# A change to a kernel

A Trainium2 kernel in raw Bass. Each change is traced through the code before it is run; then its result is given, and at the end why.

## The inputs

From the reference program:

~~~python
kernel_name = 'mk_xattn_seq_d4_seqx_r8_bd66a8'
~~~

The reference program's inputs, by name, type and shape:

~~~text
x: float32 [2, 256, 256]
ctx_2048: float32 [2, 512, 256]
mask_BxS2_ik0: int32 [2, 512]
mask_BxS2_bf1: bool [2, 512]
L0_xattn_q_w: float32 [256, 256]
L0_xattn_q_b: float32 [256]
L0_xattn_kv_w: float32 [256, 512]
L0_xattn_kv_b: float32 [512]
L0_xattn_out_w: float32 [256, 256]
L0_xattn_out_b: float32 [256]
L0_xattn_postnorm_w: float32 [256]
L0_xattn_mlp_w1: float32 [256, 1024]
L0_xattn_mlp_b1: float32 [1024]
L0_xattn_mlp_w2: float32 [1024, 256]
L0_xattn_mlp_b2: float32 [256]
L1_xattn_ln1_scale: float32 [256]
L1_xattn_ln1_offset: float32 [256]
L1_xattn_wq1: float32 [256, 2048]
L1_xattn_bq1: float32 [2048]
L1_xattn_wk1: float32 [256, 2048]
L1_xattn_bk1: float32 [2048]
L1_xattn_wv1: float32 [256, 2048]
L1_xattn_bv1: float32 [2048]
L1_xattn_wo1: float32 [2048, 256]
L1_xattn_bo1: float32 [256]
L1_xattn_bias_k1: float32 [1, 1, 16, 128]
L1_xattn_bias_v1: float32 [1, 1, 16, 128]
L1_xattn_ln2_scale: float32 [256]
L1_xattn_ln2_offset: float32 [256]
L1_xattn_wq2: float32 [256, 2048]
L1_xattn_bq2: float32 [2048]
L1_xattn_wk2: float32 [256, 2048]
L1_xattn_bk2: float32 [2048]
L1_xattn_wv2: float32 [256, 2048]
L1_xattn_bv2: float32 [2048]
L1_xattn_wo2: float32 [2048, 256]
L1_xattn_bo2: float32 [256]
L1_xattn_bias_k2: float32 [1, 1, 16, 128]
L1_xattn_bias_v2: float32 [1, 1, 16, 128]
L1_xattn_ln_mlp_scale: float32 [256]
L1_xattn_ln_mlp_offset: float32 [256]
L1_xattn_w_fc1: float32 [256, 1024]
L1_xattn_b_fc1: float32 [1024]
L1_xattn_w_fc2: float32 [1024, 256]
L1_xattn_b_fc2: float32 [256]
L2_xattn_Wq: float32 [256, 256]
L2_xattn_Wk: float32 [256, 256]
L2_xattn_Wv: float32 [256, 256]
L2_xattn_Wo: float32 [256, 256]
L2_xattn_ln_gamma: float32 [256]
L2_xattn_ln_beta: float32 [256]
L2_xattn_gate: float32 [1]
L3_xattn_ln1_w: float32 [256]
L3_xattn_ln1_b: float32 [256]
L3_xattn_q_w: float32 [256, 256]
L3_xattn_q_b: float32 [256]
L3_xattn_k_w: float32 [256, 256]
L3_xattn_k_b: float32 [256]
L3_xattn_v_w: float32 [256, 256]
L3_xattn_v_b: float32 [256]
L3_xattn_cproj_w: float32 [256, 256]
L3_xattn_cproj_b: float32 [256]
L3_xattn_ln2_w: float32 [256]
L3_xattn_ln2_b: float32 [256]
L3_xattn_fc_w: float32 [256, 1024]
L3_xattn_fc_b: float32 [1024]
L3_xattn_proj_w: float32 [1024, 256]
L3_xattn_proj_b: float32 [256]
~~~

## The kernel

This version passes the check below. Parts that the changes do not touch are left out, as marked.

~~~python
from contextlib import ExitStack
import numpy as np
import concourse.bass as bass
from concourse import mybir
F32 = mybir.dt.float32
F32R = mybir.dt.float32r
I32 = mybir.dt.int32
U8 = mybir.dt.uint8
ALU = mybir.AluOpType
ACT = mybir.ActivationFunctionType
AX = mybir.AxisListType
P = 128
B = 2
Q = 256
S = 512
D = 256
KT = D // P
ROWS = B * Q
RT = ROWS // P
CT = B * S // P
H = 16
DN = D // H
DW = 128
# ... lines 24 to 28 left out
def raw(ap):
    return ap.bitcast(F32)
class Ring:
# ... lines 32 to 34 left out
        self.full = sem(f"{name}_full")
        self.hi_done = sem(f"{name}_hi_done")
        self.free = [sem(f"{name}_free{i}") for i in range(self.n)]
        self.regular = regular
    def bank(self, job):
        return self.banks[job % self.n]
    def wait_bank(self, pe, job, late=0):
        if self.regular or job >= self.n:
            pe.wait_ge(self.free[job % self.n], job // self.n + late)
    def wait_evacuated(self, engine, job, late=0):
        engine.wait_ge(self.free[job % self.n], job // self.n + 1 + late)
    def freed_by(self, job):
        return self.free[job % self.n]
def product3(nc, out, lhs, rhs, start, stop, loose=False):
    (lh, ll), (rh, rl) = lhs, rhs
    nc.tensor.matmul(out, lh, rh, start=start, stop=False, skip_group_check=loose)
    nc.tensor.matmul(out, lh, rl, start=False, stop=False, skip_group_check=loose)
    return nc.tensor.matmul(out, ll, rh, start=False, stop=stop, skip_group_check=loose)
def both(pair, index):
    return tuple(t[index] for t in pair)
class Chain:
    def __init__(self, engine, done):
        self.engine, self.done, self.count = engine, done, 0
    def __call__(self, instruction):
        self.count += 1
        instruction.then_inc(self.done, 1)
        self.engine.wait_ge(self.done, self.count)
def row_statistics(nc, link, rows, tiles, stats, moments, shifted, eps, centred):
    for t in range(tiles):
        last = nc.vector.bn_stats(stats[:, t, :], rows[:, t, :])
# ... lines 65 to 67 left out
        last = nc.vector.bn_aggr(moments[:, t, :], stats[:, t, :])
# ... lines 69 to 75 left out
class Phase:
# ... lines 77 to 86 left out
    def sb(self, name, shape, dt=F32):
        return self.ctx.enter_context(self.nc.sbuf_tensor(f"{self.name}_{name}", shape, dt))
    def hilo(self, name, shape):
        return self.sb(name + "_hi", shape, F32R), self.sb(name + "_lo", shape, F32R)
    def psum(self, n):
        return [self.ctx.enter_context(self.nc.psum_tensor(f"{self.name}_bank{i}", [P, 512], F32)) for i in range(n)]
    def sem(self, name):
        self.sems.append(self.nc.alloc_semaphore(f"{self.name}_{name}"))
        return self.sems[-1]
    def ring(self, banks, regular=False):
        return Ring(banks, self.sem, "ring", regular)
    def block(self):
        return self.ctx.enter_context(self.nc.Block())
def transpose_context(nc, io, keep):
    with Phase(nc, "prep") as ph:
        ctx_rows = ph.sb("ctx_rows", [P, CT, D])
        ring = ph.ring(ph.psum(4))
        loaded, cleared, ident_ready = ph.sem("loaded"), ph.sem("cleared"), ph.sem("ident_ready")
        block = ph.block()
        jobs = [(keep["ctxT"], ctx_rows, kt, 4 * g) for kt in range(KT) for g in range(CT // 4)]
        jobs += [(keep["latT"], keep["x"], kt, 0) for kt in range(KT)]
        @block.sync
        def _(sp):
            sp.dma_start(ctx_rows[:, :, :], io["ctx_2048"].rearrange("b (t p) d -> p (b t) d", p=P)).then_inc(loaded, 16)
            sp.dma_start(keep["x"][:, :, :], io["x"].rearrange("b (t p) d -> p (b t) d", p=P)).then_inc(loaded, 16)
        @block.gpsimd
        def _(pool):
            nc.gpsimd.memset(keep["ident"][:, :], 0.0).then_inc(cleared, 1)
            pool.wait_ge(cleared, 1)
            nc.gpsimd.affine_select(out=keep["ident"][:, :], in_=keep["ident"][:, :], compare_op=ALU.not_equal, fill=1.0,
                                    base=0, pattern=[[-1, P]], channel_multiplier=1).then_inc(ident_ready, 1)
        @block.tensor
        def _(pe):
            pe.wait_ge(loaded, 32)
            pe.wait_ge(ident_ready, 1)
            for job, (_, rows, kt, t0) in enumerate(jobs):
                ring.wait_bank(pe, job)
                for t in range(4):
                    last = nc.tensor.transpose(ring.bank(job)[:, t * P:(t + 1) * P],
                                               rows[:, t0 + t, kt * P:(kt + 1) * P], keep["ident"][:, :])
                last.then_inc(ring.full, 1)
        @block.scalar
        def _(act):
            for job, (to, _, kt, t0) in enumerate(jobs):
                act.wait_ge(ring.full, job + 1)
                nc.scalar.copy(to[0][:, kt, t0 * P:t0 * P + 512], ring.bank(job)[:, :]).then_inc(ring.hi_done, 1)
        @block.vector
        def _(dve):
            for job, (to, _, kt, t0) in enumerate(jobs):
                dve.wait_ge(ring.hi_done, job + 1)
                nc.vector.tensor_tensor(to[1][:, kt, t0 * P:t0 * P + 512], ring.bank(job)[:, :],
                                        raw(to[0][:, kt, t0 * P:t0 * P + 512]), ALU.subtract).then_inc(ring.freed_by(job), 1)
def narrow_attention(nc, io, keep, cfg):
    name, nk, queries, sources = cfg["name"], cfg["nk"], cfg["queries"], cfg["keys"]
    nkt = nk // P
    extra = nk - S
    quads = H // 4
    units = B * quads
    OCTETS = B * KT
    with Phase(nc, name) as ph:
        w_qkv = ph.sb("w_qkv", [P, 2, 3, 512], F32R)
        w_out = ph.sb("w_out", [P, 2, 2, 512], F32R)
        bias = ph.sb("bias", [P, 8])
        out_bias = ph.sb("out_bias", [P, D])
        gate = ph.sb("gate", [P, 1])
        mask_row = ph.sb("mask_row", [1, B, nk], F32R)
        q_parts = ph.sb("q_parts", [P, 2, KT, ROWS], F32R)
        qT = [q_parts[:, part, :, :] for part in range(2)]
        kT = ph.hilo("kT", [P, KT, B * nk])
# ... lines 156 to 162 left out
        TSLOTS = 5
        probsT = ph.sb("probsT", [P, TSLOTS, 2 * nkt * P])
        flat = probsT[:, :, :].rearrange("p s n -> p (s n)")
        stage = flat[:, 0:5 * 512].rearrange("p (i n) -> p i n", i=5)
        if cfg["bias_values"]:
# ... lines 168 to 170 left out
            spread = ph.sb("spread", [P, 2, H, H])
            wide_loaded, spread_clear, spread_ready = ph.sem("wide_loaded"), ph.sem("spread_clear"), ph.sem("spread_ready")
        mask_raw = flat[0:1, 5 * 512:5 * 512 + B * S].bitcast(cfg["mask_dtype"])[:, 0:B * S]
        neg_max, row_sum, inverse = (ph.sb(n, [P, small_slots]) for n in ("neg_max", "row_sum", "inverse"))
        attended = [ph.sb("attended_hi", [P, quads, ROWS], F32R), q_parts[:, :, :, :].rearrange("p s k n -> p (s k) n")]
        slot_width = -(-nk // 512) * 512
        score_banks = score_slots * slot_width // 512
        banks = ph.psum(8 - score_banks)
        scores = ph.ctx.enter_context(nc.psum_tensor(f"{name}_scores", [P, score_slots, slot_width], F32))
        ring = ph.ring(banks)
# ... lines 181 to 202 stand in the diff
        HEADS = units * 4
        def key_source(part, kt, b, c0, n):
            src, per = (sources[0], S) if c0 < S else (sources[1], extra)
            at = b * per + (c0 if c0 < S else c0 - S)
            return src[part][:, kt, at:at + n]
# ... lines 208 to 211 left out
        for t in range(HEADS):
            if product_before(t) is not None:
# ... lines 214 to 216 left out
        def slot_scores(m):
            return scores[:, m % score_slots, 0:nk]
        job_of = {what: u0 + i for i, what in enumerate(order)}
        o0 = u0 + len(order)
        by_act = lambda g, c: (c + (g if tj % 2 else 0)) % 2 == 0
# ... lines 222 to 230 stand in the diff
                    sp.dma_start(out_bias[:, :], io[cfg["out_bias"]].partition_broadcast(P)).then_inc(small_loaded, 16)
            if cfg["bias_values"]:
# ... lines 233 to 253 stand in the diff
                for a in range(2):
                    for c, (kp, qp) in enumerate(((0, 0), (0, 1), (1, 0))):
                        row = 64 * a + 16 * c
                        for to, of, at, n in ((k_stack[r][row:row + 16, :, :], k_dram[kp], b * nk, nk),
                                              (q_stack[r][row:row + 16, a:8:2, :], q_dram[qp], b * Q, Q)):
                            heads = of[kt * P:(kt + 1) * P, at:at + n].rearrange("(t a r) n -> a r t n", a=2, r=DN)[a]
                            sp.dma_start(raw(to), heads).then_inc(stack_loaded[r], 16)
                    row = 64 * a + 48
                    sp.dma_start(raw(k_stack[r][row:row + 1, :, :]),
                                 mask_dram[0:1, b:b + 1, :].broadcast_to([1, 4, nk])).then_inc(stack_loaded[r], 16)
        stack_dmas = 14
# ... lines 265 to 275 stand in the diff
                    nc.gpsimd.memset(raw(q_stack[r][64 * a + 32:64 * a + 64, a:8:2, :]), 1.0).then_inc(cleared[r], 1)
                pool.wait_ge(cleared[r], 2)
                if r:
                    pool.wait_ge(ring.full, u0)
                nc.gpsimd.memset(raw(k_stack[r][:, :, :]), 0.0).then_inc(cleared[r], 1)
            for m in range(2 * HEADS):
                slot, small = m % probs_slots, m % small_slots
                if m % 2 == 0:
                    pool.wait_ge(exp_done, m + 2)
                    nc.gpsimd.tensor_tensor(inverse[:, small:small + 2], row_sum[:, small:small + 2],
                                            minus_one[:, 0:2], ALU.pow).then_inc(inverse_done, 1)
                    pool.wait_ge(inverse_done, m // 2 + 1)
                nc.gpsimd.tensor_scalar(probs[:, slot, :], probs[:, slot, :], inverse[:, small:small + 1], 1.0,
# ... lines 289 to 308 stand in the diff
                pe.wait_ge(w_lo, 3)
                ring.wait_bank(pe, job)
                for t in range(2):
                    for kt in range(KT):
                        last = product3(nc, ring.bank(job)[:, t * D:(t + 1) * D],
                                        [key_source(part, kt, b, (t0 + t) * P, P) for part in range(2)],
                                        [t_[:, kt, :] for t_ in wv], kt == 0, kt == KT - 1)
                last.then_inc(ring.full, 1)
            if cfg["bias_values"]:
# ... lines 318 to 323 left out
                last.then_inc(ring.full, 1)
            def transpose_head(g):
                pe.wait_ge(normed, 2 * g + 2)
                for c in range(tj):
# ... lines 328 to 333 left out
                    last.then_inc(ring.full, 1)
            def product_v(unit):
# ... lines 336 to 338 left out
                for back in range(ring.n):
                    ring.wait_evacuated(pe, unit_copies(unit)[-1 - back])
                for kt in range(nkt):
                    for j in range(4):
                        g = 4 * unit + j
                        moving = probsT[:, g % TSLOTS, :].rearrange("p (t k n) -> p t k n", t=2, k=nkt)[:, :, kt, :]
                        last = nc.tensor.matmul(ring.bank(job)[32 * j:32 * j + 32, 0:Q],
                                                v[:, b * nkt + kt, 32 * (4 * quad + j):32 * (4 * quad + j) + 32],
                                                moving, start=kt == 0, stop=kt == nkt - 1)
                last.then_inc(ring.full, 1)
            for g in range(HEADS + LAG):
# ... lines 350 to 363 left out
                if t >= 0:
                    if product_before(t) is not None:
# ... lines 366 to 369 left out
            pe.wait_ge(w_lo, 5)
            for t in range(RT):
                job = o0 + t
                ring.wait_bank(pe, job)
                for quad in range(quads):
# ... lines 375 to 400 stand in the diff
                for t in range(2):
                    last = nc.scalar.copy(v[:, b * nkt + t0 + t, :].rearrange("p (h d) -> p h d", h=H)[:, :, 0:DN],
                                          ring.bank(job)[:, t * D:(t + 1) * D].rearrange("p (h d) -> p h d", h=H))
                last.then_inc(ring.freed_by(job), 1)
            if cfg["bias_values"]:
                act.wait_ge(ring.full, m0 + 1)
                nc.scalar.copy(keep["bias_values"][:, :, :].rearrange("h i n -> h (i n)"),
                               ring.bank(m0)[0:H, 0:2 * D]).then_inc(ring.freed_by(m0), 1)
            def evacuate(t):
                if product_before(t) is not None:
                    high_v(product_before(t))
                for c in range(tj):
                    if by_act(t, c):
                        job = job_of["T", t, c]
                        act.wait_ge(ring.full, job + 1)
                        nc.scalar.copy(probsT[:, t % TSLOTS, c * 512:(c + 1) * 512],
                                       ring.bank(job)[:, :]).then_inc(ring.freed_by(job), 1)
            def high_v(unit):
                job = job_of["V", unit, 0]
                b, quad = divmod(unit, quads)
                act.wait_ge(ring.full, job + 1)
                nc.scalar.activation(attended[0][:, quad, b * Q:(b + 1) * Q], ring.bank(job)[:, 0:Q], ACT.Identity,
                                     bias=bias[:, 4 + quad:5 + quad]).then_inc(ring.hi_done, 1)
            for g in range(HEADS + LAG):
                if g < HEADS:
                    for m in (2 * g, 2 * g + 1):
                        small = m % small_slots
                        act.wait_ge(max_done, m + 1)
                        if m >= probs_slots:
                            act.wait_ge(ring.full, job_of["T", (m - probs_slots) // 2, tj - 1] + 1)
                        nc.scalar.activation(probs[:, m % probs_slots, :], slot_scores(m), ACT.Exp,
                                             bias=neg_max[:, small:small + 1],
                                             accum_out=row_sum[:, small:small + 1]).then_inc(exp_done, 1)
                if g >= LAG:
                    evacuate(g - LAG)
            high_v(units - 1)
# ... lines 437 to 447 stand in the diff
            nc.vector.tensor_scalar(mask_row[0:1, :, 0:S], mask_raw[0:1, :].rearrange("o (b s) -> o b s", b=B), 0.0, MASKED,
                                    ALU.is_equal, ALU.mult).then_inc(mask_ready, 1)
            dve.wait_ge(bias_ready, 1)
            def low(job, nth, out, col, n):
# ... lines 452 to 461 stand in the diff
                for i in range(2):
                    last = nc.vector.tensor_tensor(spread[:, i, :, :].rearrange("p a b -> p (a b)")[:, 0:H * H:H + 1],
                                                   wide_cols[:, i, 3, :], wide_cols[:, i, 2, :], ALU.subtract)
                last.then_inc(spread_ready, 1)
# ... lines 466 to 473 stand in the diff
                    for m in (2 * g, 2 * g + 1):
                        small = m % small_slots
                        dve.wait_ge(scores_full, m + 1)
                        nc.vector.tensor_reduce(neg_max[:, small:small + 1], slot_scores(m), AX.X, ALU.max,
                                                negate=True).then_inc(max_done, 1)
                if t >= 0:
                    if product_before(t) is not None:
                        low_v(product_before(t))
                    for c in range(tj):
                        if not by_act(t, c):
                            job = job_of["T", t, c]
                            dve.wait_ge(ring.full, job + 1)
                            nc.vector.tensor_copy(probsT[:, t % TSLOTS, c * 512:(c + 1) * 512],
                                                  ring.bank(job)[:, :]).then_inc(ring.freed_by(job), 1)
# ... lines 488 to 494 left out
            for t in range(RT):
                job = o0 + t
                rows = (keep["x"] if cfg["in_place"] else keep["sum"])[:, t, :]
                dve.wait_ge(ring.full, job + 1)
                nc.vector.scalar_tensor_tensor(rows, ring.bank(job)[:, 0:D], gate[:, 0:1] if cfg["gated"] else 1.0, rows,
                                               ALU.mult, ALU.add).then_inc(ring.freed_by(job), 1)
def normalised_rows(nc, io, keep, name, lnp, out, eps, context=False):
    with Phase(nc, name) as ph:
        parts = NormParts(ph, lnp, CT if context else RT)
        rows = ph.sb("ctx_rows", [P, CT, D]) if context else keep["x"]
        rows_loaded = ph.sem("rows_loaded")
        ring = ph.ring(ph.psum(4))
        block = ph.block()
        @block.sync
        def _(sp):
            parts.load(sp, io)
            if context:
                sp.dma_start(rows[:, :, :], io["ctx_2048"].rearrange("b (t p) d -> p (b t) d", p=P)).then_inc(rows_loaded, 16)
        @block.gpsimd
        def _(pool):
            parts.root(nc, pool)
        @block.tensor
        def _(pe):
            parts.transpose(nc, pe, ring, keep)
        @block.scalar
        def _(act):
            parts.scale(nc, act, ring)
        @block.vector
        def _(dve):
            link = Chain(dve, parts.dve_done)
            if context:
                dve.wait_ge(rows_loaded, 16)
            parts.normalise(nc, dve, link, rows, eps, True)
            parts.split(nc, dve, link, ring, out)
# ... lines 529 to 534 stand in the diff
        self.shifted, self.power, self.rstd = ph.sb("shifted", [P, tiles]), ph.sb("power", [P, tiles]), ph.sb("rstd", [P, tiles])
        self.scale_shift = ph.sb("scale_shift", [P, 4])
# ... lines 537 to 571 stand in the diff
    def split(self, nc, dve, link, ring, out):
        for job, (kt, t0) in enumerate(self.jobs, self.first):
            hi, lo, whole = (t[:, kt, t0 * P:t0 * P + 512] for t in (*out, self.whole))
            dve.wait_ge(ring.hi_done, job + 1)
            link(nc.vector.tensor_copy(hi, whole))
            nc.vector.tensor_tensor(lo, whole, raw(hi), ALU.subtract).then_inc(ring.freed_by(job), 1)
def mlp(nc, io, keep, cfg):
    with Phase(nc, cfg["name"]) as ph:
        parts = NormParts(ph, cfg["lnp"])
        stage = ph.sb("stage", [P, 8, 512])
# ... lines 582 to 584 left out
        hT = ph.hilo("hT", [P, KT, ROWS])
# ... lines 586 to 588 left out
        ring = ph.ring(ph.psum(4))
        loaded = [ph.sem(f"loaded{i}") for i in range(4)]
        small_loaded, w_hi, w_lo = ph.sem("small_loaded"), ph.sem("w_hi"), ph.sem("w_lo")
        stored = keep["stored"]
        block = ph.block()
        w1 = [t[:, 0:4, :].rearrange("p (k s) n -> p k (s n)", k=KT) for t in w]
        w2 = [t[:, 4:8, :].rearrange("p s (g n) -> p (s g) n", g=2) for t in w]
        rows = keep[cfg["rows"]]
# ... lines 597 to 599 left out
        def _(sp):
            parts.load(sp, io)
            for i in range(4):
                sp.dma_start(stage[:, 2 * i:2 * i + 2, :], io[cfg["w"]][:, 2 * i:2 * i + 2, :]).then_inc(loaded[i], 16)
            sp.dma_start(b1[:, :], io[cfg["b1"]]).then_inc(small_loaded, 16)
            sp.dma_start(b2[:, :], io[cfg["b2"]].partition_broadcast(P)).then_inc(small_loaded, 16)
            if fold:
                fold.load(sp, io)
            if cfg["out"] is not None:
                for t in range(RT):
                    ring.wait_evacuated(sp, down0 + t)
                    sp.dma_start(io["out"].rearrange("b (t p) d -> p (b t) d", p=P)[:, t, :], keep["x"][:, t, :]).then_inc(stored, 16)
                sp.wait_ge(stored, 16 * RT)
        @block.gpsimd
        def _(pool):
            parts.root(nc, pool)
            if fold:
                fold.multiply(nc, pool)
        @block.tensor
        def _(pe):
            parts.transpose(nc, pe, ring, keep)
            for m in range(FT):
                job = up0 + m
                if m == 0:
                    ring.wait_evacuated(pe, 0)
                    ring.wait_evacuated(pe, 1)
                pe.wait_ge(w_lo, 4)
                ring.wait_bank(pe, job)
                for kt in range(KT):
                    last = product3(nc, ring.bank(job)[:, :], [t[:, kt, m * P:(m + 1) * P] for t in w1],
                                    [t[:, kt, :] for t in hT], kt == 0, kt == KT - 1)
                last.then_inc(ring.full, 1)
            pe.wait_ge(w_lo, 8)
            for t in range(RT):
                job = down0 + t
                ring.wait_bank(pe, job)
                for f in range(FT):
                    if t == 0:
                        ring.wait_evacuated(pe, up0 + f)
                    last = product3(nc, ring.bank(job)[:, 0:D], [x[:, f, t * P:(t + 1) * P] for x in hidden],
                                    [x[:, f, :] for x in w2], f == 0, f == FT - 1)
                last.then_inc(ring.full, 1)
        @block.scalar
        def _(act):
            for i in range(8):
                act.wait_ge(loaded[i // 2], 16)
                nc.scalar.copy(w[0][:, i, :], stage[:, i, :]).then_inc(w_hi, 1)
            parts.scale(nc, act, ring)
            act.wait_ge(small_loaded, 32)
            for m in range(FT):
                job = up0 + m
                act.wait_ge(ring.full, job + 1)
                if m >= 2:
                    ring.wait_evacuated(act, job - 2)
                nc.scalar.activation(activated[:, m % 2, :], ring.bank(job)[:, :], cfg["gelu"],
                                     bias=b1[:, m:m + 1]).then_inc(ring.hi_done, 1)
        @block.vector
        def _(dve):
            link = Chain(dve, parts.dve_done)
# ... lines 659 to 681 left out
class BiasKeyFold:
    def __init__(self, ph):
        self.wq = [ph.sb(f"fold_wq{i}", [P, KT, H * DW]) for i in range(2)]
        self.bias_k = [ph.sb(f"fold_bias_k{i}", [P, H * DW]) for i in range(2)]
        self.loaded = [ph.sem(f"fold_loaded{i}") for i in range(2)]
        self.multiplied = ph.sem("fold_multiplied")
    def load(self, sp, io):
        for i in range(2):
            sp.dma_start(self.bias_k[i][:, :], io[f"L1_bias_k{i + 1}"].partition_broadcast(P)).then_inc(self.loaded[i], 16)
            sp.dma_start(self.wq[i][:, :, :], io[f"L1_wq{i + 1}"].rearrange("(k p) n -> p k n", p=P)).then_inc(self.loaded[i], 16)
# ... lines 692 to 703 left out
def wide_attention(nc, io, keep, cfg):
# ... lines 705 to 707 left out
    scale = float(DW) ** -0.5
    PROJ = [("q", 0), ("q", 1), ("k", 0, 0), ("k", 0, 1), ("k", 1, 0), ("k", 1, 1)] + [("v", t) for t in range(0, CT, 2)]
    SHARES = [PROJ[0:3], PROJ[3:6], PROJ[6:8], PROJ[8:10]]
    FIRST = PROJ[2:]
    with Phase(nc, name) as ph:
        stage = [ph.sb(f"stage{j}", [P, 2048]) for j in range(2)]
# ... lines 714 to 720 left out
        out_bias = ph.sb("out_bias", [P, D])
# ... lines 722 to 728 left out
        parts = NormParts(ph, f"L1_ln{i}p", first=len(FIRST))
# ... lines 730 to 733 left out
        ring = ph.ring(banks)
        loaded, small_loaded = [ph.sem(f"loaded{j}") for j in range(2)], ph.sem("small_loaded")
        pool_done, w_ready, wo_ready = ph.sem("pool_done"), ph.sem("w_ready"), ph.sem("wo_ready")
        cols_scaled, out_done, scores_full = ph.sem("cols_scaled"), ph.sem("out_done"), ph.sem("scores_full")
        max_done, exp_done, normed, dve_done = ph.sem("max_done"), ph.sem("exp_done"), ph.sem("normed"), ph.sem("dve_done")
# ... lines 739 to 741 left out
        block = ph.block()
# ... lines 743 to 745 left out
        for item in FIRST + ["norm0", "norm1", "bias_scores"] + PROJ[0:2]:
# ... lines 747 to 767 left out
        def _(sp):
            for c in FIRST_ORDER:
                sp.dma_start(stage[0][:, c * 512:(c + 1) * 512],
                             io[f"L1_w{i}"][0][:, c * 512:(c + 1) * 512]).then_inc(first_loaded[c], 16)
                if c == 1:
                    parts.load(sp, io)
                    sp.dma_start(cols[:, :, :], io[f"L1_cols{i}"]).then_inc(small_loaded, 16)
                    sp.dma_start(bk[:, :], io[f"L1_bk{i}"]).then_inc(small_loaded, 16)
                    sp.dma_start(out_bias[:, :], io[f"L1_bo{i}"].partition_broadcast(P)).then_inc(small_loaded, 16)
            for p in range(1, PAIRS):
                if p == 2:
                    sp.wait_ge(first_lo, 3)
                if p >= 2:
                    sp.wait_ge(wo_ready, p - 1)
                sp.dma_start(stage[p % 2][:, :], io[f"L1_w{i}"][p]).then_inc(loaded[p % 2], 16)
        @block.gpsimd
        def _(pool):
            link = Chain(pool, pool_done)
            nc.gpsimd.memset(ones[:, :], 1.0).then_inc(ones_set, 1)
            parts.root(nc, pool)
            for p in range(PAIRS):
# ... lines 789 to 801 left out
                part = stage[j][:, 1536:2048]
# ... lines 803 to 806 left out
        def _(pe):
            def project(p, item):
                j, job = p % 2, job_of[p, item]
                wq, wk, wv = ([t[:, c * 512:(c + 1) * 512].rearrange("p (k n) -> p k n", k=KT) for t in w[j]] for c in range(3))
# ... lines 811 to 826 left out
            def score(g):
# ... lines 828 to 830 left out
                for qt in range(2):
                    at = b * Q + qt * P
# ... lines 833 to 908 left out
                last = nc.tensor.transpose(ring.bank(job)[0:H, t * P:(t + 1) * P], bias_probs[:, t, :], keep["ident"][:, :])
# ... lines 910 to 912 left out
                last = nc.tensor.matmul(sums[:, t, :], bias_probsT[:, t * P:(t + 1) * P], keep["bias_values"][:, i - 1, :],
                                        start=False, stop=True, skip_group_check=True)
# ... lines 915 to 927 left out
        def _(act):
# ... lines 929 to 971 left out
        def _(dve):
            link = Chain(dve, dve_done)
            highs = [0]
            def low(job, out, column, n=512):
                highs[0] += 1
                dve.wait_ge(ring.hi_done, highs[0])
                source = ring.bank(job)[:, 0:n]
                if column is None:
                    nc.vector.tensor_tensor(out[1], source, raw(out[0]), ALU.subtract).then_inc(ring.freed_by(job), 1)
                else:
                    nc.vector.scalar_tensor_tensor(out[1], source, column, raw(out[0]), ALU.add,
                                                   ALU.subtract).then_inc(ring.freed_by(job), 1)
            def low_weights(n, c):
                dve.wait_ge(first_hi, n)
                part = np.s_[:, c * 512:(c + 1) * 512]
                nc.vector.scalar_tensor_tensor(w[0][1][part], stage[0][part], 1.0 if c else scale, raw(w[0][0][part]),
                                               ALU.mult, ALU.subtract).then_inc(first_lo, 1)
            norm_link = Chain(dve, parts.dve_done)
# ... lines 990 to 994 left out
            nc.vector.tensor_scalar(cols[:, 0, :], cols[:, 0, :], scale, None, ALU.mult).then_inc(cols_scaled, 1)
            dve.wait_ge(cols_scaled, 1)
            dve.wait_ge(ones_set, 1)
            dve.wait_ge(parts.normed_ready, 1)
# ... lines 999 to 1007 left out
            dve.wait_ge(ring.hi_done, highs[0])
# ... lines 1009 to 1013 left out
            for g in range(LAST + 2):
# ... lines 1015 to 1027 left out
                if g <= LAST:
# ... lines 1029 to 1032 left out
                    for qt in range(2):
                        nc.vector.tensor_scalar(probs[:, s, qt, :], probs[:, s, qt, :], inverse[:, qt:qt + 1], None,
                                                ALU.mult).then_inc(normed, 1)
# ... lines 1036 to 1044 left out
def program(nc, io):
    with ExitStack() as ctx:
        def sb(name, shape, dt=F32):
            return ctx.enter_context(nc.sbuf_tensor(name, shape, dt))
        keep = {"x": sb("x_rows", [P, RT, D]), "sum": sb("sum_rows", [P, RT, D]), "ident": sb("ident", [P, P]),
                "bias_scores": sb("bias_scores", [P, RT, H]), "neg_bias_scores": sb("neg_bias_scores", [P, RT, H]),
                "bias_values": sb("bias_values", [H, 2, D]), "folded": sb("folded", [P, 2, KT, H])}
        for name, n in (("ctxT", B * S), ("latT", ROWS)):
            keep[name] = sb(name + "_hi", [P, KT, n], F32R), sb(name + "_lo", [P, KT, n], F32R)
        keep["stored"] = ctx.enter_context(nc.semaphore("stored"))
        keep["hT"] = keep["latT"]
# ... lines 1056 to 1062 stand in the diff
            cfg = dict(name=f"L1a{i}", index=i)
# ... lines 1064 to 1103 stand in the diff
    a = {name: np.asarray(value) for name, value in inputs.items()}
    def tiles(w):
        return w.reshape(-1, P, w.shape[1]).transpose(1, 0, 2)
    def columns(vector):
        return vector.reshape(-1, P).T
    def padded_heads(w):
        out = np.zeros((H, 32, w.shape[1]), w.dtype)
        out[:, 0:DN] = w.reshape(H, DN, -1)
        return out.reshape(H * 32, -1)
    def narrow(q, k, v, o):
        return np.concatenate([tiles(w).reshape(P, -1, 512) for w in (q, k, v, padded_heads(o))], axis=1)
# ... lines 1115 to 1142 left out
    for n in (1, 2):
        wq, wk, wv, wo = (a[f"L1_xattn_w{m}{n}"] for m in "qkvo")
# ... lines 1145 to 1151 left out
    arrays, io = {}, {}
    for name, value in t.items():
        arrays[f"in_{name}"] = np.ascontiguousarray(value)
        io[name] = nc.dram_tensor(f"in_{name}", value.shape, mybir.dt.from_np(value.dtype), kind="ExternalInput").ap()
    io["out"] = nc.dram_tensor("out_x", (B, Q, D), F32, kind="ExternalOutput").ap()
# ... lines 1157 to 1159 left out
~~~

## The check

Each version is built for the chip and then run in the instruction-level simulator with its race detector on. The run must end, and the outputs must be finite and agree with the reference within bounds. A version can fail by a data race, a semaphore race, a deadlock, NaN or inf, wrong values, a read of memory that it has not written, or a refusal by the build. The simulator fills memory that was never written with NaN and refuses most reads of bytes that still belong to an earlier tile.

## Change 1, to the kernel above

~~~diff
--- before.py
+++ after.py
@@ -181,22 +181,25 @@
         q_dram = nc.dram_tensor(f"{name}_q_dram", [2, D, ROWS], F32).ap()
         k_dram = nc.dram_tensor(f"{name}_k_dram", [2, D, B * nk], F32).ap()
         mask_dram = nc.dram_tensor(f"{name}_mask_dram", [1, B, nk], F32).ap()
-        written = [ph.sem(f"written{i}") for i in range(KT)]
+        written = [ph.sem(f"written{o}") for o in range(OCTETS)]
         loaded, small_loaded = [ph.sem(f"loaded{i}") for i in range(5)], ph.sem("small_loaded")
-        q_scaled, w_hi, w_lo = ph.sem("q_scaled"), ph.sem("w_hi"), ph.sem("w_lo")
+        w_hi, w_lo = ph.sem("w_hi"), ph.sem("w_lo")
         zeroed, padded, cleared, mask_ready, gate_ready, resid_ready = ph.sem("zeroed"), ph.sem("padded"), [ph.sem(f"cleared{i}") for i in range(2)], ph.sem("mask_ready"), ph.sem("gate_ready"), ph.sem("resid_ready")
         stack_loaded = [ph.sem(f"stack_loaded{i}") for i in range(2)]
         scores_full, max_done, exp_done = ph.sem("scores_full"), ph.sem("max_done"), ph.sem("exp_done")
         inverse_done, normed, dve_done, bias_ready = ph.sem("inverse_done"), ph.sem("normed"), ph.sem("dve_done"), ph.sem("bias_ready")
         block = ph.block()
+        WEIGHTS = (1, 0, 2, 3, 4)
         w = [[w_qkv[:, part, i, :] if i < 3 else w_out[:, part, i - 3, :] for i in range(5)] for part in range(2)]
         wq, wk, wv = ([w[part][i].rearrange("p (k n) -> p k n", k=KT) for part in range(2)] for i in range(3))
         wo = [w_out[:, part, :, :].rearrange("p s (g n) -> p (s g) n", g=2) for part in range(2)]
-        q_jobs = [(mt,) for mt in range(KT)]
-        k_jobs = [(mt, b, c0, n) for mt in range(KT) for b in range(B) for c0, n in ([(0, S)] + ([(S, extra)] if extra else []))]
+        key_jobs = {(mt, b): [("k", mt, b, c0, n) for c0, n in ([(0, S)] + ([(S, extra)] if extra else []))]
+                    for mt in range(KT) for b in range(B)}
+        front = key_jobs[0, 0] + key_jobs[1, 0] + (key_jobs[0, 1] if cfg["rows"] else [])
+        parts = NormParts(ph, cfg["lnp"], first=len(front)) if cfg["rows"] else None
+        front += (["rows"] * KT if parts else []) + [("q", 0), ("q", 1)] + ([] if parts else key_jobs[0, 1]) + key_jobs[1, 1]
         v_jobs = [(b, 2 * i) for b in range(B) for i in range(nkt // 2)]
-        k0 = len(q_jobs)
-        v0 = k0 + len(k_jobs)
+        v0 = len(front)
         m0 = v0 + len(v_jobs)
         u0 = m0 + (1 if cfg["bias_values"] else 0)
         tj = 2 * nkt // 4
@@ -222,9 +225,11 @@
         unit_copies = lambda unit: [job_of["T", 4 * unit + j, c] for j in range(4) for c in range(tj)]
         @block.sync
         def _(sp):
-            for i in range(5):
+            for i in WEIGHTS:
                 sp.dma_start(stage[:, i, :], io[cfg["w"]][:, i, :]).then_inc(loaded[i], 16)
-                if i == 0:
+                if i == WEIGHTS[0]:
+                    if parts:
+                        parts.load(sp, io)
                     sp.dma_start(bias[:, :], io[cfg["bias"]]).then_inc(small_loaded, 16)
                     sp.dma_start(mask_raw[:, :], io[cfg["mask"]]).then_inc(small_loaded, 16)
                     sp.dma_start(gate[:, :], io[cfg["gate"]].partition_broadcast(P)).then_inc(small_loaded, 16)
@@ -233,21 +238,23 @@
                 for i in range(2):
                     sp.dma_start(wide_cols[:, i, :, :], io[f"L1_cols{i + 1}"]).then_inc(wide_loaded, 16)
                     sp.dma_start(wide_wo[i], io[f"L1_wo{i + 1}"].rearrange("(h p) n -> p h n", p=P)).then_inc(wide_loaded, 16)
-            for kt in range(KT):
-                ring.wait_evacuated(sp, kt)
-                k_last = k0 + (kt + 1) * len(k_jobs) // KT - 1
-                ring.wait_evacuated(sp, k_last)
+            def write(o):
+                b, kt = divmod(o, KT)
+                ring.wait_evacuated(sp, max(front.index(("q", kt)), front.index(key_jobs[kt, b][-1])))
+                rows = slice(kt * P, (kt + 1) * P)
                 for part in range(2):
-                    rows = slice(kt * P, (kt + 1) * P)
-                    sp.dma_start(q_dram[part, rows, :], raw(qT[part][:, kt, :])).then_inc(written[kt], 16)
-                    sp.dma_start(k_dram[part, rows, :], raw(kT[part][:, kt, :])).then_inc(written[kt], 16)
-                if kt == 0:
+                    for of, at, n, to in ((qT[part][:, kt, :], b * Q, Q, q_dram), (kT[part][:, kt, :], b * nk, nk, k_dram)):
+                        sp.dma_start(to[part, rows, at:at + n], raw(of[:, at:at + n])).then_inc(written[o], 16)
+                if o == 0:
                     sp.wait_ge(mask_ready, 1)
-                    sp.dma_start(mask_dram, raw(mask_row[:, :, :])).then_inc(written[kt], 16)
+                    sp.dma_start(mask_dram, raw(mask_row[:, :, :])).then_inc(written[o], 16)
             for o in range(OCTETS):
                 b, kt, r = o // KT, o % KT, o % 2
-                if b == 0:
-                    sp.wait_ge(written[kt], 64 if kt else 80)
+                if o < 3:
+                    write(o)
+                if o == 2:
+                    write(3)
+                sp.wait_ge(written[o], 64 if o else 80)
                 sp.wait_ge(cleared[r], 3)
                 if o >= 2:
                     sp.wait_ge(scores_full, 16 * (o - 1))
@@ -265,11 +272,14 @@
         @block.gpsimd
         def _(pool):
             nc.gpsimd.memset(minus_one[:, :], -1.0)
-            nc.gpsimd.memset(raw(mask_row[:, :, :]), 0.0)
-            nc.gpsimd.memset(v[:, :, :], 0.0).then_inc(padded, 1)
-            if cfg["bias_values"]:
-                nc.gpsimd.memset(spread[:, :, :, :], 0.0).then_inc(spread_clear, 1)
+            nc.gpsimd.memset(raw(mask_row[:, :, :]), 0.0).then_inc(padded, 1)
             for r in range(2):
+                if r:
+                    nc.gpsimd.memset(v[:, :, :], 0.0).then_inc(padded, 1)
+                    if parts:
+                        parts.root(nc, pool)
+                    if cfg["bias_values"]:
+                        nc.gpsimd.memset(spread[:, :, :, :], 0.0).then_inc(spread_clear, 1)
                 nc.gpsimd.memset(raw(q_stack[r][:, :, :]), 0.0).then_inc(zeroed, 1)
                 pool.wait_ge(zeroed, r + 1)
                 for a in range(2):
@@ -289,20 +299,24 @@
                                         ALU.mult, ALU.mult).then_inc(normed, 1)
         @block.tensor
         def _(pe):
-            for job, (mt,) in enumerate(q_jobs):
-                pe.wait_ge(w_lo, 1)
+            for job, item in enumerate(front):
+                if item == "rows":
+                    if job == parts.first:
+                        parts.transpose(nc, pe, ring, keep)
+                    continue
                 ring.wait_bank(pe, job)
+                kind, mt = item[0:2]
+                pe.wait_ge(w_lo, 2 if kind == "q" else 1)
+                if kind == "q" and parts:
+                    for back in range(KT):
+                        ring.wait_evacuated(pe, parts.first + back)
                 for kt in range(KT):
-                    last = product3(nc, ring.bank(job)[:, :], [t[:, kt, mt * P:(mt + 1) * P] for t in wq],
-                                    [t[:, kt, :] for t in queries], kt == 0, kt == KT - 1)
-                last.then_inc(ring.full, 1)
-            for i, (mt, b, c0, n) in enumerate(k_jobs):
-                job = k0 + i
-                pe.wait_ge(w_lo, 2)
-                ring.wait_bank(pe, job)
-                for kt in range(KT):
-                    last = product3(nc, ring.bank(job)[:, 0:n], [t[:, kt, mt * P:(mt + 1) * P] for t in wk],
-                                    [key_source(part, kt, b, c0, n) for part in range(2)], kt == 0, kt == KT - 1)
+                    if kind == "q":
+                        out, moving, weight = ring.bank(job)[:, :], [t[:, kt, :] for t in queries], wq
+                    else:
+                        b, c0, n = item[2:]
+                        out, moving, weight = ring.bank(job)[:, 0:n], [key_source(part, kt, b, c0, n) for part in range(2)], wk
+                    last = product3(nc, out, [t[:, kt, mt * P:(mt + 1) * P] for t in weight], moving, kt == 0, kt == KT - 1)
                 last.then_inc(ring.full, 1)
             for i, (b, t0) in enumerate(v_jobs):
                 job = v0 + i
@@ -375,26 +389,30 @@
                     last = product3(nc, ring.bank(job)[:, 0:D], [x[:, quad, t * P:(t + 1) * P] for x in attended],
                                     [x[:, quad, :] for x in wo], quad == 0, quad == quads - 1)
                 last.then_inc(ring.full, 1)
+        def projected(item):
+            if item[0] == "q":
+                return [t[:, item[1], :] for t in qT], ROWS, item[1]
+            kind, mt, b, c0, n = item
+            return [t[:, mt, b * nk + c0:b * nk + c0 + n] for t in kT], n, 2 + mt
         @block.scalar
         def _(act):
-            act.wait_ge(q_scaled, 1)
-            for i in range(5):
+            for i in WEIGHTS:
                 act.wait_ge(loaded[i], 16)
-                nc.scalar.copy(w[0][i], stage[:, i, :]).then_inc(w_hi, 1)
+                nc.scalar.mul(w[0][i], stage[:, i, :], 1.0 if i else cfg["scale"]).then_inc(w_hi, 1)
             act.wait_ge(small_loaded, 64)
             if cfg["gated"]:
                 nc.scalar.activation(gate[:, :], gate[:, :], ACT.Tanh).then_inc(gate_ready, 1)
             act.wait_ge(bias_ready, 1)
-            for job in range(len(q_jobs)):
+            for job, item in enumerate(front):
+                if item == "rows":
+                    if job == parts.first:
+                        parts.scale(nc, act, ring)
+                    continue
+                out, n, column = projected(item)
                 act.wait_ge(ring.full, job + 1)
-                nc.scalar.activation(qT[0][:, job, :], ring.bank(job)[:, :], ACT.Identity,
-                                     bias=bias[:, job:job + 1]).then_inc(ring.hi_done, 1)
-            for i, (mt, b, c0, n) in enumerate(k_jobs):
-                job = k0 + i
-                act.wait_ge(ring.full, job + 1)
-                nc.scalar.activation(kT[0][:, mt, b * nk + c0:b * nk + c0 + n], ring.bank(job)[:, 0:n], ACT.Identity,
-                                     bias=bias[:, 2 + mt:3 + mt]).then_inc(ring.hi_done, 1)
-            act.wait_ge(padded, 1)
+                nc.scalar.activation(out[0], ring.bank(job)[:, 0:n], ACT.Identity,
+                                     bias=bias[:, column:column + 1]).then_inc(ring.hi_done, 1)
+            act.wait_ge(padded, 2)
             for i, (b, t0) in enumerate(v_jobs):
                 job = v0 + i
                 act.wait_ge(ring.full, job + 1)
@@ -437,11 +455,15 @@
         @block.vector
         def _(dve):
             link = Chain(dve, dve_done)
-            dve.wait_ge(loaded[0], 16)
-            nc.vector.tensor_scalar(stage[:, 0, :], stage[:, 0, :], cfg["scale"], None, ALU.mult).then_inc(q_scaled, 1)
-            for i in range(5):
-                dve.wait_ge(w_hi, i + 1)
-                nc.vector.tensor_tensor(w[1][i], stage[:, i, :], raw(w[0][i]), ALU.subtract).then_inc(w_lo, 1)
+            if parts:
+                norm_link = Chain(dve, parts.dve_done)
+                parts.statistics(nc, norm_link, keep["x"], 1e-5, True)
+            for n, i in enumerate(WEIGHTS):
+                dve.wait_ge(w_hi, n + 1)
+                nc.vector.scalar_tensor_tensor(w[1][i], stage[:, i, :], 1.0 if i else cfg["scale"], raw(w[0][i]),
+                                               ALU.mult, ALU.subtract).then_inc(w_lo, 1)
+                if n == 1 and parts:
+                    parts.apply(nc, dve, keep["x"], True)
             dve.wait_ge(small_loaded, 64)
             dve.wait_ge(padded, 1)
             nc.vector.tensor_scalar(bias[:, 0:2], bias[:, 0:2], cfg["scale"], None, ALU.mult).then_inc(bias_ready, 1)
@@ -452,10 +474,13 @@
                 dve.wait_ge(ring.hi_done, nth + 1)
                 nc.vector.scalar_tensor_tensor(out[1], ring.bank(job)[:, 0:n], bias[:, col:col + 1], raw(out[0]),
                                                ALU.add, ALU.subtract).then_inc(ring.freed_by(job), 1)
-            for job in range(len(q_jobs)):
-                low(job, job, [t[:, job, :] for t in qT], job, 512)
-            for i, (mt, b, c0, n) in enumerate(k_jobs):
-                low(k0 + i, k0 + i, [t[:, mt, b * nk + c0:b * nk + c0 + n] for t in kT], 2 + mt, n)
+            for job, item in enumerate(front):
+                if item == "rows":
+                    if job == parts.first:
+                        parts.split(nc, dve, norm_link, ring, queries)
+                    continue
+                out, n, column = projected(item)
+                low(job, job, out, column, n)
             if cfg["bias_values"]:
                 dve.wait_ge(wide_loaded, 64)
                 dve.wait_ge(spread_clear, 1)
@@ -466,8 +491,8 @@
             def low_v(unit):
                 b, quad = divmod(unit, quads)
                 low(job_of["V", unit, 0], v0 + unit, [t[:, quad, b * Q:(b + 1) * Q] for t in attended], 4 + quad, Q)
-            dve.wait_ge(written[0], 80)
-            dve.wait_ge(written[1], 64)
+            for o in range(OCTETS):
+                dve.wait_ge(written[o], 64 if o else 80)
             for g in range(HEADS + LAG):
                 t = g - LAG
                 if g < HEADS:
@@ -529,6 +554,12 @@
 class NormParts:
     def __init__(self, ph, lnp, tiles=RT, first=0):
         self.lnp, self.tiles, self.first = lnp, tiles, first
+        self.jobs = [(kt, 4 * g) for kt in range(KT) for g in range(tiles // 4)]
+        self.plain = lnp is None
+        if self.plain:
+            self.whole = ph.sb("whole", [P, KT, tiles * P])
+            self.dve_done = ph.sem("norm_step")
+            return
         self.normed = ph.sb("normed", [P, tiles, D])
         self.whole = ph.sb("whole", [P, KT, tiles * P])
         self.stats, self.moments = ph.sb("stats", [P, tiles, 6]), ph.sb("moments", [P, tiles, 2])
@@ -537,35 +568,52 @@
         self.cols_loaded, self.power_set = ph.sem("cols_loaded"), ph.sem("power_set")
         self.shifted_ready, self.rstd_ready, self.normed_ready = ph.sem("shifted_ready"), ph.sem("rstd_ready"), ph.sem("normed_ready")
         self.dve_done = ph.sem("norm_step")
-        self.jobs = [(kt, 4 * g) for kt in range(KT) for g in range(tiles // 4)]
     def load(self, sp, io):
+        if self.plain:
+            return
         sp.dma_start(self.scale_shift[:, :], io[self.lnp]).then_inc(self.cols_loaded, 16)
     def root(self, nc, pool):
+        if self.plain:
+            return
         nc.gpsimd.memset(self.power[:, :], -0.5).then_inc(self.power_set, 1)
         pool.wait_ge(self.power_set, 1)
         pool.wait_ge(self.shifted_ready, 1)
         nc.gpsimd.tensor_tensor(self.rstd[:, :], self.shifted[:, :], self.power[:, :], ALU.pow).then_inc(self.rstd_ready, 1)
-    def normalise(self, nc, dve, link, rows, eps, centred):
+    def statistics(self, nc, link, rows, eps, centred):
+        if self.plain:
+            return
         row_statistics(nc, link, rows, self.tiles, self.stats, self.moments, self.shifted, eps,
                        centred).then_inc(self.shifted_ready, 1)
+    def apply(self, nc, dve, rows, centred):
+        if self.plain:
+            return
         dve.wait_ge(self.rstd_ready, 1)
         for t in range(self.tiles):
             mean = self.moments[:, t, 0:1] if centred else 0.0
             last = nc.vector.tensor_scalar(self.normed[:, t, :], rows[:, t, :], mean, self.rstd[:, t:t + 1],
                                            ALU.subtract, ALU.mult)
         last.then_inc(self.normed_ready, 1)
+    def normalise(self, nc, dve, link, rows, eps, centred):
+        self.statistics(nc, link, rows, eps, centred)
+        self.apply(nc, dve, rows, centred)
     def transpose(self, nc, pe, ring, keep):
-        pe.wait_ge(self.normed_ready, 1)
+        if not self.plain:
+            pe.wait_ge(self.normed_ready, 1)
+        rows = keep["x"] if self.plain else self.normed
         for job, (kt, t0) in enumerate(self.jobs, self.first):
             ring.wait_bank(pe, job)
             for t in range(4):
                 last = nc.tensor.transpose(ring.bank(job)[:, t * P:(t + 1) * P],
-                                           self.normed[:, t0 + t, kt * P:(kt + 1) * P], keep["ident"][:, :])
+                                           rows[:, t0 + t, kt * P:(kt + 1) * P], keep["ident"][:, :])
             last.then_inc(ring.full, 1)
     def scale(self, nc, act, ring):
-        act.wait_ge(self.cols_loaded, 16)
+        if not self.plain:
+            act.wait_ge(self.cols_loaded, 16)
         for job, (kt, t0) in enumerate(self.jobs, self.first):
             act.wait_ge(ring.full, job + 1)
+            if self.plain:
+                nc.scalar.copy(self.whole[:, kt, t0 * P:t0 * P + 512], ring.bank(job)[:, :]).then_inc(ring.hi_done, 1)
+                continue
             nc.scalar.activation(self.whole[:, kt, t0 * P:t0 * P + 512], ring.bank(job)[:, :], ACT.Identity,
                                  bias=self.scale_shift[:, 2 + kt:3 + kt],
                                  scale=self.scale_shift[:, kt:kt + 1]).then_inc(ring.hi_done, 1)
@@ -1056,7 +1104,7 @@
         transpose_context(nc, io, keep)
         narrow_attention(nc, io, keep, dict(
             name="L0a", nk=S + Q, queries=keep["latT"], keys=[keep["ctxT"], keep["latT"]], mask="mask_ik0", mask_dtype=I32,
-            w="L0_w", bias="L0_bias", out_bias="L0_bo", gate="L2_gate", gated=False, scale=1.0 / DN, in_place=False, bias_values=True))
+            w="L0_w", bias="L0_bias", out_bias="L0_bo", gate="L2_gate", gated=False, scale=1.0 / DN, in_place=False, bias_values=True, rows=False))
         mlp(nc, io, keep, dict(name="L0m", rows="sum", lnp="L0_lnp", eps=1e-6, centred=False, w="L0_wm", b1="L0_b1", b2="L0_b2",
                                gelu=ACT.Gelu_apprx_tanh, out=None, fold=True))
         for i in (1, 2):
@@ -1064,40 +1112,17 @@
             wide_attention(nc, io, keep, cfg)
         mlp(nc, io, keep, dict(name="L1m", rows="x", lnp="L1_lnmp", eps=1e-5, centred=True, w="L1_wm", b1="L1_b1", b2="L1_b2",
                                gelu=ACT.Gelu, out=None, fold=False))
-        plain_rows(nc, keep)
         with Phase(nc, "L2") as ph:
             audT = ph.hilo("audT", [P, KT, B * S])
             normalised_rows(nc, io, keep, "L2c", "L2_lnp", audT, 1e-5, context=True)
             narrow_attention(nc, io, keep, dict(
-                name="L2a", nk=S, queries=keep["hT"], keys=[audT], mask="mask_bf1", mask_dtype=U8,
+                name="L2a", nk=S, rows=True, lnp=None, queries=keep["hT"], keys=[audT], mask="mask_bf1", mask_dtype=U8,
                 w="L2_w", bias="L2_bias", out_bias="L2_bo", gate="L2_gate", gated=True, scale=DN ** -0.5, in_place=True, bias_values=False))
-        normalised_rows(nc, io, keep, "L3q", "L3_ln1p", keep["hT"], 1e-5)
         narrow_attention(nc, io, keep, dict(
-            name="L3a", nk=S, queries=keep["hT"], keys=[keep["ctxT"]], mask="mask_bf1", mask_dtype=U8,
+            name="L3a", nk=S, rows=True, lnp="L3_ln1p", queries=keep["hT"], keys=[keep["ctxT"]], mask="mask_bf1", mask_dtype=U8,
             w="L3_w", bias="L3_bias", out_bias="L3_bo", gate="L2_gate", gated=False, scale=DN ** -0.5, in_place=True, bias_values=False))
         mlp(nc, io, keep, dict(name="L3m", rows="x", lnp="L3_ln2p", eps=1e-5, centred=True, w="L3_wm", b1="L3_b1", b2="L3_b2",
                                gelu=ACT.Gelu_apprx_tanh, out="out", fold=False))
-def plain_rows(nc, keep):
-    with Phase(nc, "L2q") as ph:
-        ring = ph.ring(ph.psum(4))
-        block = ph.block()
-        @block.tensor
-        def _(pe):
-            for kt in range(KT):
-                for t in range(RT):
-                    last = nc.tensor.transpose(ring.bank(kt)[:, t * P:(t + 1) * P], keep["x"][:, t, kt * P:(kt + 1) * P],
-                                               keep["ident"][:, :])
-                last.then_inc(ring.full, 1)
-        @block.scalar
-        def _(act):
-            for kt in range(KT):
-                act.wait_ge(ring.full, kt + 1)
-                nc.scalar.copy(keep["hT"][0][:, kt, :], ring.bank(kt)[:, :]).then_inc(ring.hi_done, 1)
-        @block.vector
-        def _(dve):
-            for kt in range(KT):
-                dve.wait_ge(ring.hi_done, kt + 1)
-                nc.vector.tensor_tensor(keep["hT"][1][:, kt, :], ring.bank(kt)[:, :], raw(keep["hT"][0][:, kt, :]), ALU.subtract)
 def kernel(**inputs):
     import concourse.bacc as bacc
     from concourse.bass_utils import run_bass_kernel_spmd as run
~~~

### Trace

1. The hunks, in order.
- Setup: `written` goes from KT to OCTETS = 4 semaphores. `q_scaled` goes. `WEIGHTS = (1, 0, 2, 3, 4)`. `front` replaces `q_jobs` and `k_jobs`. `NormParts` is made inside the narrow phase, after `ph.block()`.
- SP: weights load in the new order, with `parts.load`. `write(o)` stores one (b, kt) slice of q and k.
- Pool: `padded` now counts mask_row, then v. The memsets of v and spread and `parts.root` move into r = 1.
- PE, ACT, DVE: loops over `front`. The scale is folded into `scalar.mul` and `scalar_tensor_tensor`.
- DVE: waits for all four `written`.
- `NormParts`: plain mode; `normalise` is split into `statistics` and `apply`.
- Program: `plain_rows` and the L3q phase go.

2. Job numbering. L0 has nk = 768, extra = 256, so each (mt, b) gives two key jobs. `front` is 4 keys, q at 4 and 5, then keys at 6-7 and 8-9: length 10, the old 2 + 8. L2 and L3 have nk = 512: keys at 0, 1, 2, rows at 3 and 4, q at 5 and 6, key (1,1) at 7; v0 = 8. `parts.first` is 3, and `self.jobs` for tiles = 4 is [(0,0), (1,0)], numbered 3 and 4. The `continue` skips the second "rows", so each is done once.

3. Semaphores per job. Does every front job give one `ring.full`, one `ring.hi_done` and one free? The projections do, through `last.then_inc(ring.full, 1)`, the activation and `low`. Rows do through `transpose`, `scale` (plain: the `copy` with `hi_done`) and `split`, which ends in `ring.freed_by(job)`. After the front `hi_done` is v0, and `low_v` uses nth = v0 + unit, waiting for v0 + unit + 1. The v copies raise only `freed_by`, so the count agrees.

4. Weights. ACT in order 1, 0, 2, 3, 4 waits `loaded[i]`, writes hi and raises `w_hi`; DVE at n waits `w_hi` n + 1. `w_lo` 1 means wk, 2 adds wq, 3 wv, 5 wo. PE waits 2 for q, 1 for k, 3 for v and 5 for the output product. Could the scale be lost or doubled? DVE no longer rewrites stage; hi is rounded stage·scale, and lo is `stage * scale - hi`. Index 0 is wq wherever it stands in the order, and the bias is still scaled once.

5. Queries. In L2 and L3 q reads `keep["hT"]`, now written in the same phase. Who orders it? DVE `split` writes hi, `link` waits for it, lo follows and frees jobs 3 and 4. PE for q runs `ring.wait_evacuated(pe, parts.first + back)` for both. Keys read audT or ctxT, never hT, in these phases, so running jobs 0 to 2 first is harmless.

6. Removed `plain_rows`. It transposed keep["x"] with PE and held no cross-phase wait of its own. In plain mode `transpose` uses the same rows and ident, ACT copies PSUM to `whole` in fp32, and DVE takes hi and whole - hi, so the values are as before. The in-place update of x comes after the last products' `ring.full`, long after those transposes.

7. L3 norm. DVE runs `statistics` first and raises `shifted_ready`. Pool's r = 0 has only its own `zeroed` and `cleared` waits; at r = 1 it clears v and runs `root`, then raises `rstd_ready`. DVE reaches `apply` after two weights and waits for it. A cycle? Pool needs only DVE's first instructions; `pool.wait_ge(ring.full, u0)` comes after `root`. eps 1e-5 and centred True match the removed call. `cols_loaded` is a separate semaphore, so `small_loaded` stays at four DMAs, 64.

8. `padded`. DVE's wait of 1 protects mask_row, whose memset increments first; the r = 0 waits stand between it and the v memset. ACT waits 2 before writing v. Both memsets are Pool's, in program order, so 1 cannot stand for v alone. spread is still fenced by `spread_clear`.

9. SP. In L2 write(0) waits for max(5, 0) = 5, write(1) for 6, write(2) for 5, write(3) for 7. In L0 these are 4, 5, 7 and 9. Does the later job cover the earlier? `low` runs in job order on DVE, strict FIFO by the Trainium skill's tensor engine page, and each waits for its ACT high half. Each write makes 2 parts × 2 tensors = 4 DMAs, 64, plus the mask at o = 0, 80. The waits take the full totals. The stack loads at o read rows kt, columns b·Q and b·nk: exactly the slice that write stored. Mask rows for later o were covered by the 80.

10. Deadlock around DVE's four waits. write(2) and write(3) come at o = 2, before `scores_full`, but after o = 1 waits `cleared[1]` of 3. That needs Pool past `ring.full` u0, so PE through v and m0. v needs ACT, which needs `padded` 2; m0 needs `spread_ready`, which DVE raises before its `written` waits. So DVE's wait can be met without any head's maximum.

11. Aliasing. attended lo lies in q_parts; `low_v` writes it after all four waits, so every DMA reading q has finished. k_stack, q_stack and v are declared in lines left out. The clears of v and spread move later, and k_stack[1] keeps its `ring.full` wait. No printed line makes these regions share bytes with a new access.

12. Space. L2a gains `whole`, 2·512·4 = 4 KiB. L3a gains normed and whole, 8 KiB, plus small tiles, without audT's 16 KiB. L0a gains nothing, and its kT, probsT and v are larger by 8, 10 and 8 KiB if v follows nkt. The growth fits below L0a's visible footprint; probs is left out, so no full total is formed.

13. Allocation after `ph.block()`. `NormParts` enters its tensors in the ExitStack after the Block, so they close before the Block's exit. Does this let another tensor take the bytes during the block? Nothing else is allocated in the phase after those tiles before the stack unwinds. What the exit of Block emits is not printed, so this remains a small doubt.

14. Operands. `scalar_tensor_tensor` has two SBUF inputs, both starting at partition 0. Pool touches no PSUM in the moved code. `of[:, at:at + n]` keeps partitions in dim 0. Removed names `k0`, `q_jobs` and `q_scaled` occur in no printed line left behind.

15. Weighing: no fault follows from the printed lines. The riskiest new access is q reading hT written in the same phase, closed by `ring.wait_evacuated(pe, parts.first + back)`. The next is the split DRAM staging, closed by `sp.wait_ge(written[o], 64 if o else 80)`. The forecast is a pass, with the hidden aliases and the late allocation as the remaining risk.

Verdict before the run: it passes the check (chance of passing: 80 in 100).

### Result

The version passed the check.

## Why change 1 passed

A near version deadlocked:

~~~text
DeadlockException: Deadlock detected!
simulate(): machine quiescent with 45 timeline(s) still parked — deadlock:
  core 0 I-1675: parked on SemWait { wait: SyncWait { sync_type: semaphore, id: 132, ant_name: Some("L0a_max_done"), wait_mode: sem_ge_imm, wait_value: Some(1), wait_reg: None }, receive_overhead_ns: 8 }
  core 0 I-2017: parked on SemWait { wait: SyncWait { sync_type: semaphore, id: 113, ant_name: Some("L0a_written3"), wait_mode: sem_ge_imm, wait_value: Some(64), wait_reg: None }, receive_overhead_ns: 11 }
[cut]
~~~

From that version to this one:

~~~diff
--- before.py
+++ after.py
@@ -239,6 +239,6 @@
                     sp.dma_start(wide_cols[:, i, :, :], io[f"L1_cols{i + 1}"]).then_inc(wide_loaded, 16)
                     sp.dma_start(wide_wo[i], io[f"L1_wo{i + 1}"].rearrange("(h p) n -> p h n", p=P)).then_inc(wide_loaded, 16)
-            for o in range(OCTETS):
-                b, kt, r = o // KT, o % KT, o % 2
+            def write(o):
+                b, kt = divmod(o, KT)
                 ring.wait_evacuated(sp, max(front.index(("q", kt)), front.index(key_jobs[kt, b][-1])))
                 rows = slice(kt * P, (kt + 1) * P)
@@ -249,4 +249,10 @@
                     sp.wait_ge(mask_ready, 1)
                     sp.dma_start(mask_dram, raw(mask_row[:, :, :])).then_inc(written[o], 16)
+            for o in range(OCTETS):
+                b, kt, r = o // KT, o % KT, o % 2
+                if o < 3:
+                    write(o)
+                if o == 2:
+                    write(3)
                 sp.wait_ge(written[o], 64 if o else 80)
                 sp.wait_ge(cleared[r], 3)
~~~

The riskiest place is the new DVE wait before the first maximum: `for o in range(OCTETS): dve.wait_ge(written[o], 64 if o else 80)`. It is met only if SP issues all four writes without needing a maximum first.

SP at octet 2 waits `scores_full` for 16 * (2 - 1) = 16. Those score tiles need slots of 1024 columns, two banks each in L0a. PSUM's 8 banks hold at most four, so PE must reuse slots, which needs the maxima; its reuse wait stands in lines left out.

In the near version each write stood at the head of its own octet's trip. SP parked on `scores_full` in octet 2, so the fourth write was never issued. The message fits: I-2017 waits `L0a_written3` for 64, DVE's wait, and I-1675 waits `L0a_max_done` for 1, ACT's first exp. SP's own wait is in the cut part, so its place in the cycle is likely, not named.

Here `if o == 2: write(3)` comes before that trip's `scores_full` wait. The fourth write's evacuation wait, job 9 in L0a, needs only the projections. What octet 1 waits for, `cleared[1]` of 3, comes from Pool after `ring.full` reaches u0, also before any maximum. The rule, that no wait may depend on a later issue of its own waiter, comes from the code and the message. Neither version was run on a chip.

The trace in hindsight. The forecast was right. Step 10 decided it: it placed both late writes before `scores_full` and traced octet 1's wait through Pool, PE, ACT and DVE to work that needs no maximum. It did not spell out that a fourth write after that wait would close a cycle, which the near run shows.

The recount agrees: evacuation jobs 5, 6, 5, 7 in L2 and 4, 5, 7, 9 in L0, with totals 80 and 64.

Step 10's spread dependency of the m0 job, step 11's aliases and step 12's width of v rest on left-out lines. The pass settles, for the build and simulator only, the late allocation doubted in step 13 and the space in step 12.

To carry over. When an engine's single up-front wait comes to cover several DMAs, check that the issuing queue reaches every one of them before any of its own waits that needs the waiting engine's later work.
